# A change to a kernel

A Trainium2 kernel in raw Bass. Each change is traced through the code before it is run; then its result is given, and at the end why.

## The inputs

From the reference program:

~~~python
kernel_name = 'mk_decoder_postln_d1_seqx_r8_9555d8'
~~~

The reference program's inputs, by name, type and shape:

~~~text
x: float32 [4, 256, 256]
ctx_2048: float32 [4, 64, 256]
mask_BxS2_bk0: bool [4, 64]
L0_attn_Wq: float32 [256, 256]
L0_attn_Wk: float32 [256, 256]
L0_attn_Wv: float32 [256, 256]
L0_attn_Wo: float32 [256, 256]
L0_attn_gate: float32 [1, 16, 1, 1]
L0_xattn_norm_w: float32 [256]
L0_xattn_wq: float32 [256, 256]
L0_xattn_wk: float32 [256, 256]
L0_xattn_wv: float32 [256, 256]
L0_xattn_wo: float32 [256, 256]
L0_xattn_wg: float32 [256, 256]
L0_ffn_gate_w: float32 [64, 256]
L0_ffn_wg: float32 [64, 256, 96]
L0_ffn_wu: float32 [64, 256, 96]
L0_ffn_wd: float32 [64, 96, 256]
~~~

## The kernel

This version passes the check below. Parts that the changes do not touch are left out, as marked.

~~~python
from contextlib import ExitStack
import concourse.bass as bass
from concourse import mybir
import numpy as np
ALU = mybir.AluOpType
ACT = mybir.ActivationFunctionType
F32 = mybir.dt.float32
BF16 = mybir.dt.bfloat16
I32 = mybir.dt.int32
U8 = mybir.dt.uint8
AX = mybir.AxisListType
B, T, D = 4, 256, 256
P = 128
NT, NC = T // P, D // P
NH, HD = 16, 16
# ... lines 16 to 20 left out
E, TOPK, INNER, CAP = 64, 8, 96, 64
PAIRS = E // 2
RING = 7
# ... lines 24 to 27 left out
ROW = D + E + 1
NTOK = B * T
TILES = NTOK // P
ROWS = NTOK + CAP
# ... lines 32 to 34 left out
CHAINS = 3
# ... lines 36 to 38 left out
SPLIT_ROWS = 6 * HD
GRP = 8
W_NAMES = ("q", "k", "v", "o", "xq", "xg", "xo", "xk", "xv")
CONST = {}
_at = 0
for _n, _w in (("cos", T), ("sin", T), ("ident", P), ("head_of_row", HC), ("xhead_of_row", HC),
               ("half_of_row", 2), ("key", NT), ("dump", 1), ("place_of_row", NH), ("later", P),
               ("base_slot", E)):
    CONST[_n] = slice(_at, _at + _w)
    _at += _w
CONST_W = _at
PARAM_W = NH + NC
def build(nc, x_tok, x_feat, weights, router, params, ctx_feat, mask_row, mask_col, consts,
          wgu, wd, out):
    with ExitStack() as ctx:
# ... lines 54 to 71 left out
        con = sb("con", [P, CONST_W])
# ... lines 73 to 77 left out
        cos, sin, ident = (con[:, CONST[n]] for n in ("cos", "sin", "ident"))
# ... lines 79 to 83 left out
        qk = carve([2, NC, T])
        parts = carve([2, 3, NC, T], BF16)
        rest = rot_b
# ... lines 87 to 95 left out
        r_lin = sb("r_lin", [P, NT, NH])
# ... lines 97 to 104 left out
        mv = sb("mv", [P, NT, 2])
# ... lines 106 to 108 left out
        shift = sb("shift", [P, 3, NT])
# ... lines 110 to 113 left out
        ctx_sb = carve([NC, B, 2, MEM], of="middle")
        maskr = sb("maskr", [1, B, MEM], U8)
        maskc = sb("maskc", [P, B], U8)
        maskf = sb("maskf", [P, B])
        mbias = sb("mbias", [1, B, HC, MEM], BF16)
        ones_row = sb("ones_row", [1, P], BF16)
        xk_f = carve([NC, B, MEM], of="middle")
        xk_blk = carve([NC, HC, MEM], of="middle")
        xv_m = carve([B, NH, HD], of="middle")
        xv_blk = carve([B, NH // 2, 2, HD], of="middle")
# ... lines 124 to 143 left out
        ones_sq = sb("ones_sq", [P, P], BF16)
# ... lines 145 to 153 left out
        zeros = sb("zeros", [P, ROW])
# ... lines 155 to 168 left out
        gu_sb = sb("gu_sb", [P, RING, 2, NC, 2, INNER])
        wd_sb = sb("wd_sb", [INNER, RING, 2, D])
# ... lines 171 to 174 left out
        MID_FROM, MID_TO = RING + LATE, RING + LATE + MID
        def place(p):
            if RING <= p < RING + LATE:
                return late_gu[:, p - RING], late_wd[:, p - RING]
            if MID_FROM <= p < MID_TO:
                return mid_gu[:, p - MID_FROM], mid_wd[:, p - MID_FROM]
            r = p if p < RING else (p - LATE - MID) % RING
# ... lines 182 to 184 left out
        def loaded(p):
            if RING <= p < RING + LATE:
                g = (p - RING) // LATE_GRP
# ... lines 188 to 191 left out
            n = p if p < RING else p - LATE - MID
            return S["gu"][n % RING], 32 * (n // RING + 1)
        ACCS = 2 * CHAINS
# ... lines 195 to 199 left out
        fin_base = [32 * len(range(t, PAIRS - LATE - MID, RING)) if t < RING else 0 for t in range(TILES)]
# ... lines 201 to 216 left out
        acc_d = [nc.dram_tensor(f"acc_d{c}", [2 * ROWS, D], F32, kind="Internal").ap() for c in range(CHAINS)]
        PER = dict(
            xf_in=16, xt_in=16, qk_mm=1, v_mm=1, rot=2, rope=2, v_ev=1, high=1, rest_r=1, mid=1, low=1,
            op_in=16 * 2 * SPLIT_ROWS // HD, fmin=1, fexp=1, feat=1, kfeat_mm=1, kfeat_ev=1,
            mem_mm=1, memory=1, lin_mm=1, s1_mm=GRP, s1_max=GRP, nmax_hi=1, nmax_lo=1, nmax_mm=1, nmax_rows=2, nmax_rows2=2,
            s2_mm=GRP, s2_exp=GRP, av_mm=GRP // 2, att_ev=2, att_mm=1, r_lin=4, r_att=2, mix=2, mixed=1, mixed_mm=1, mixed_ev=1, o_mm=1,
            res1=1, stats=4, mv=4, var=4, rstd=2, shift=4, x1=2, x1_mm=1, x1_ev=1,
            xq_mm=1, xq_ev=1, gate_mm=1, gate_th=2, kblk=2, x_mm=2, xmax=2, xsub=2, xexp=2,
            xpt_mm=2, xpt_ev=2, xav_mm=2, rsum=NT + 2, rsum_mm=1, rsum_ev=1, xatt=1, xo_mm=1, ygate=1, res2=1,
            x2=2, x2_mm=1, x2_ev=1, lg_mm=1, lmax=1, lbias=1, eprob=2, top=2, tsum=1,
# ... lines 227 to 229 left out
        S = {n: ctx.enter_context(nc.semaphore(n)) for n in PER}
        for n in ("consts", "wqk_in", "wv_in", "w_in", "par_in", "ctx_in", "gates", "setup", "zeroed", "first_key", "vzero",
                  "zero_out", "maskf", "mbias", "xk_mm", "xk_ev", "xv_mm", "xv_ev", "xv_blk", "k_rows", "fold", "fold_mm",
# ... lines 233 to 236 left out
        S["gu"] = [ctx.enter_context(nc.semaphore(f"gu_in{r}")) for r in range(max(RING, TILES))]
        S["gath"] = [ctx.enter_context(nc.semaphore(f"gathered{r}")) for r in range(GRING)]
        S["late"] = [ctx.enter_context(nc.semaphore(f"late_in{r}")) for r in range(-(-LATE // LATE_GRP))]
        S["scat"] = [ctx.enter_context(nc.semaphore(f"scatter{c}")) for c in range(CHAINS)]
        SEEDED = dict(
            sync=("row_out", "op_in"), gpsimd=("low",), scalar=("eprob", "xexp", "res1"),
            vector=("x2", "feat", "nmax_lo", "ygate", "mix", "pval", "sel_sum"),
# ... lines 244 to 248 left out
        def need(eng, name, b, k=None):
            eng.wait_ge(S[name], b * PER[name] + (PER[name] if k is None else k) + BASE.get(name, 0))
            if eng is nc.sync:
                passed(eng, "passed")
# ... lines 253 to 256 left out
        def passed(eng, which="passed"):
            eng.sem_inc(S[which], 1)
        def pipelined(iteration, last_batch):
            iteration(None, None, 0)
            iteration(0, None, 1)
            for a in range(1, B - 1):
                iteration(a, a - 1, a + 1)
            iteration(B - 1, B - 2, None)
            last_batch(B - 1)
        def load_pair(eng, p):
            gu_p, wd_p = place(p)
            sem, _ = loaded(p)
            eng.dma_start(gu_p, wgu[p]).then_inc(sem, 16)
            eng.dma_start(wd_p, wd[p]).then_inc(sem, 16)
        block = ctx.enter_context(nc.Block())
        @block.sync
        def _(sp):
# ... lines 274 to 276 left out
            sp.dma_start(con[:], consts).then_inc(S["consts"], 16)
            sp.dma_start(w_sb["v"][:], weights[2]).then_inc(S["wv_in"], 16)
            sp.dma_start(ctx_sb[:], ctx_feat).then_inc(S["ctx_in"], 16)
            sp.dma_start(xt[:], x_tok[0]).then_inc(S["xt_in"], 16)
            for i, n in enumerate(W_NAMES[3:], 3):
                sp.dma_start(w_sb[n][:], weights[i]).then_inc(S["w_in"], 16)
            sp.dma_start(router_sb[:], router).then_inc(S["w_in"], 16)
            def iteration(a, b, c):
# ... lines 285 to 290 stand in the diff
                        need(sp, ready, c)
                        for op, w, parts_of in ((q_op, 0, PARTS_Q), (k_op, 1, PARTS_K)):
                            for n in range(SPLIT_ROWS // HD):
                                if parts_of[n] == part:
                                    sp.dma_start(op[n * HD:(n + 1) * HD].rearrange("d (h c) t -> d h (c t)", h=HC),
                                                 parts[:, w, part].rearrange("p c t -> p (c t)")).then_inc(S["op_in"], 16)
# ... lines 297 to 312 stand in the diff
                need(sp, "x2", b)
                sp.wait_ge(S["zero_out"], 16 * (1 + CHAINS))
                sp.dma_start(acc_d[0][0:2 * NTOK].rearrange("(b t p h) d -> b h p t d", t=NT, p=P, h=2)[b, 0],
                             rows[:, :, 0:D]).then_inc(S["row_out"], 16)
            def last_batch(b):
                need(sp, "res1", b)
                sp.dma_start(xt[:], x_tok[b + 1]).then_inc(S["xt_in"], 16)
                need(sp, "o_mm", b)
                for p in range(RING, RING + LATE):
                    load_pair(sp, p)
                rows_out(b, row_last)
            pipelined(iteration, last_batch)
            sp.wait_ge(S["xf_in"], 16 * (B + 1))
            sp.wait_ge(S["xt_in"], 16 * (B + 1))
            need(sp, "idx_slot", B - 1, NT)
            for p in range(MID_FROM, MID_TO):
# ... lines 329 to 331 left out
                load_pair(sp, p)
            def load_rows(p):
                sp.dma_start(gath(p), xin_d[p * P:(p + 1) * P]).then_inc(S["gath"][p % GRING], 16)
            need(sp, "slotted", B - 1)
# ... lines 336 to 338 left out
            for p in range(PAIRS):
# ... lines 340 to 343 left out
                if p in follows:
                    sp.wait_ge(S["wd_mm"], p + 1)
                    load_pair(sp, follows[p])
            sp.wait_ge(S["wd_mm"], PAIRS)
            for c in range(CHAINS):
                sp.wait_ge(S["scat"][c], 16 * len(range(c, PAIRS, CHAINS)))
            for t in range(TILES):
                for c in range(CHAINS):
                    sp.dma_start(fin[:, t, 2 * c:2 * c + 2, :],
                                 acc_d[c].rearrange("(r h) d -> r h d", h=2)[t * P:(t + 1) * P]).then_inc(S["gu"][t], 16)
            for t in range(TILES):
                sp.wait_ge(S["fout"], t + 1)
                sp.dma_start(out[t], fin[:, t, 0, :]).then_inc(S["stored"], 16)
            sp.wait_ge(S["stored"], 16 * TILES)
            sp.wait_ge(S["row_out"], 16 * B + 1)
# ... lines 359 to 371 stand in the diff
            pool.wait_ge(S["consts"], 16)
            nc.gpsimd.tensor_copy(zeros[:, D + E:ROW], con[:, CONST["dump"]]).then_inc(S["zeroed"], 1)
            def norm_scale(b, ln):
                need(pool, "mv", b, NT * ln)
                if ln == 2:
                    need(pool, "x1", b)
                else:
                    prev(pool, "x2", b)
# ... lines 380 to 386 left out
                need(pool, "var", b, 2 + ln)
                if ln == 1:
# ... lines 389 to 392 left out
                if b < B - 1:
                    nc.gpsimd.tensor_scalar(shift[:, 2], mv[:, :, 0], -1.0, None, ALU.mult).then_inc(S["shift"], 1)
                    need(pool, "rstd", b, ln)
                    need(pool, "shift", b, 2 * ln - 1)
                    nc.gpsimd.tensor_tensor(shift[:, ln - 1], shift[:, 2], rstd, ALU.mult).then_inc(S["shift"], 1)
            def context_keys(b):
                prev(pool, "x_mm", b)
                for n in range(NC):
                    nc.gpsimd.tensor_tensor(
                        xk_blk[:, n], xk_f[:, n, bass.ds(b, 1), :].broadcast_to([P, HC, MEM]),
                        con[:, CONST["xhead_of_row"]].unsqueeze(2).broadcast_to([P, HC, MEM]), ALU.mult
                    ).then_inc(S["kblk"], 1)
            def into_slots(b, idx, rows, tiles, ranks=range(TOPK)):
                for t in tiles:
                    for k in ranks:
                        nc.gpsimd.indirect_dma_start(
                            xin_d, bass.IndirectOffsetOnAxis(ap=idx[:, t, k:k + 1], axis=0), rows[:, t, :], None,
                            bounds_check=SLOTS - 1, oob_is_err=False).then_inc(S["slotted"], 16)
            def rows_ready(b):
                if b == 0:
                    pool.wait_ge(S["zero_out"], 16 * (1 + CHAINS))
                need(pool, "idx_slot", b)
                need(pool, "wrow", b)
                need(pool, "x2", b)
                need(pool, "keycol", b, 1)
            def iteration(a, b, c):
                if b is not None:
                    norm_scale(b, 1)
                    if b == 0:
                        pool.wait_ge(S["xk_ev"], 1)
                        pool.wait_ge(S["consts"], 16)
                        context_keys(b)
# ... lines 425 to 431 stand in the diff
                    nc.gpsimd.tensor_tensor(parts[:, :, 2], rest[:], parts[:, :, 1], ALU.subtract).then_inc(S["low"], 1)
                if b is not None:
                    context_keys(b + 1)
                    norm_scale(b, 2)
            def norm_scale_of(b, t):
                need(pool, "mv", b, NT + t + 1)
# ... lines 438 to 442 left out
            def last_batch(b):
# ... lines 444 to 451 left out
                for t in range(NT):
                    need(pool, "idx_slot", b, t + 1)
                    need(pool, "wrow", b, t + 1)
                    need(pool, "x2", b, t + 1)
# ... lines 456 to 458 left out
            pool.wait_ge(S["row_out"], 16 * B + 1)
            def scatter(p):
                pool.wait_ge(S["idx_out"], p + 1)
                pool.wait_ge(S["yw"], p + 1)
                if p >= CHAINS:
                    pool.wait_ge(S["scat"][p % CHAINS], 16 * (p // CHAINS))
                nc.gpsimd.indirect_dma_start(acc_d[p % CHAINS], bass.IndirectOffsetOnAxis(ap=idx_out[:, p:p + 1], axis=0),
                                             yw[:, p % YRING, :], None, bounds_check=2 * ROWS - 1, oob_is_err=True,
                                             compute_op=ALU.add).then_inc(S["scat"][p % CHAINS], 16)
# ... lines 468 to 475 left out
        def _(act):
# ... lines 477 to 483 left out
            act.wait_ge(S["consts"], 16)
            nc.scalar.activation(k_op[SPLIT_ROWS:P],
                                 con[SPLIT_ROWS:P, CONST["place_of_row"]].unsqueeze(2).broadcast_to([32, NH, T]),
                                 ACT.Copy).then_inc(S["k_rows"], 1)
            nc.scalar.activation(identb[:], ident, ACT.Copy).then_inc(S["k_rows"], 1)
            nc.scalar.activation(later[:], con[:, CONST["later"]], ACT.Copy).then_inc(S["k_rows"], 1)
            def setup():
                act.wait_ge(S["xk_mm"], 1)
                nc.scalar.activation(xk_f[:].rearrange("p c b m -> p (c b m)"), M[:, 0, :], ACT.Copy).then_inc(S["xk_ev"], 1)
            def iteration(a, b, c):
# ... lines 494 to 502 left out
                def high_part():
                    need(act, "rope", c)
                    prev(act, "op_in", c)
                    nc.scalar.activation(parts[:, :, 0], qk[:], ACT.Copy).then_inc(S["high"], 1)
                def middle_part():
                    need(act, "rest_r", c)
                    nc.scalar.activation(parts[:, :, 1], rest[:], ACT.Copy).then_inc(S["mid"], 1)
                def attention_moved(half):
                    need(act, "av_mm", a, 2 * (half + 1))
                    nc.scalar.activation(att_f[:, 2 * half:2 * half + 2].rearrange("p g t -> p (g t)"), O[:, half, :],
# ... lines 513 to 523 left out
                def normalized(ln, dst, x_sem):
                    need(act, "shift", b, 2 * ln)
                    for t in range(NT):
                        nc.scalar.activation(dst[:, t, 0:D], res[:, t], ACT.Identity, scale=rstd[:, t:t + 1],
                                             bias=shift[:, ln - 1, t:t + 1]).then_inc(S[x_sem], 1)
                def rows():
                    prev(act, "row_out", b)
                    if b >= 1:
                        need(act, "slotted", b - 1)
                    normalized(2, row, "x2")
                def memory_moved():
                    need(act, "lin_mm", a)
                    lin = O[:, :, 0:NH * HV].rearrange("p t (h v) -> p t h v", v=HV)
                    nc.scalar.activation(mix_a[:], lin[:, :, :, 0:HD], ACT.Copy).then_inc(S["r_lin"], 1)
                    nc.scalar.activation(r_lin[:], lin[:, :, :, HD], ACT.Copy).then_inc(S["r_lin"], 1)
# ... lines 539 to 544 stand in the diff
                    nc.scalar.activation(x2_f[:].rearrange("p c t -> p (c t)"), M[:, 0, :], ACT.Copy).then_inc(S["x2_ev"], 1)
                def router_exp():
                    need(act, "lbias", b)
                    need(act, "rstd", b)
                    for t in range(NT):
                        nc.scalar.activation(eprob[:, t], M[:, 1, t * E:(t + 1) * E], ACT.Exp,
                                             bias=lbias[:, t:t + 1], scale=nrm[:, 0, t:t + 1]).then_inc(S["eprob"], 1)
# ... lines 552 to 566 left out
                if a is not None:
                    need(act, "nmax_mm", a)
                    for i in range(2):
                        nc.scalar.activation(q_op[SPLIT_ROWS:P, 4 * i:4 * i + 4],
                                             SB[0:32, 0:512].bitcast(BF16)[:, 0:T].unsqueeze(1).broadcast_to([32, 4, T]),
# ... lines 572 to 580 left out
                    exp_group(3)
                if b is not None:
                    context_turned(1)
                if c is not None:
                    high_part()
                if a is not None:
                    exp_group(4)
# ... lines 588 to 595 stand in the diff
                    if b is not None:
                        weight_sums_moved()
                    exp_group(7)
                if c is not None:
                    middle_part()
                if a is not None:
# ... lines 602 to 608 stand in the diff
                    act.wait_ge(S["setup"], 6)
                    nc.scalar.activation(vaug[:, :, :, 0:HD], O[:, 0, :].rearrange("p (t h d) -> p t h d", t=NT, h=NH),
# ... lines 611 to 616 stand in the diff
                if a is not None:
                    need(act, "mixed_mm", a)
                    nc.scalar.activation(mixed_f[:].rearrange("p c t -> p (c t)"), SB[:, 0:512], ACT.Copy).then_inc(S["mixed_ev"], 1)
                if b is not None:
# ... lines 621 to 626 stand in the diff
                def moved(ready, dst, src, sem, t):
                    need(act, ready, b, t + 1)
                    nc.scalar.activation(dst[:, :, t * P:(t + 1) * P], by_feature(src), ACT.Copy).then_inc(S[sem], 1)
                def weights_exp(t):
                    need(act, "xsub", b, t + 1)
                    nc.scalar.activation(xp[:, t], xp[:, t], ACT.Exp, scale=nrm[:, 1, t:t + 1]).then_inc(S["xexp"], 1)
                def gate_tanh(t):
# ... lines 634 to 663 left out
            for i in range(PAIRS + 3):
# ... lines 665 to 676 left out
                if i >= 3:
                    p = i - 3
                    act.wait_ge(S["wd_mm"], p + 1)
                    if p >= YRING:
                        act.wait_ge(S["scat"][(p - YRING) % CHAINS], 16 * ((p - YRING) // CHAINS + 1))
# ... lines 682 to 688 left out
        def _(dve):
            seed(dve, SEEDED["vector"])
            dve.wait_ge(S["consts"], 16)
            nc.vector.tensor_copy(keycol[:], con[:, CONST["key"]]).then_inc(S["first_key"], 1)
            def setup():
                dve.wait_ge(S["gates"], 1)
                nc.vector.tensor_scalar(gate_tmp[:], gate_tmp[:], 1.0, None, ALU.add).then_inc(S["gates"], 1)
                dve.wait_ge(S["gates"], 2)
                nc.vector.reciprocal(gate_mem[:], gate_tmp[:]).then_inc(S["gates"], 1)
                dve.wait_ge(S["gates"], 3)
# ... lines 699 to 704 stand in the diff
                dve.wait_ge(S["maskf"], 1)
                for b in range(B):
                    if b % 2 == 0:
                        dve.wait_ge(S["xv_mm"], b // 2 + 1)
# ... lines 709 to 720 stand in the diff
                for w in ("xq", "xg"):
                    for c in range(NC):
                        nc.vector.tensor_scalar(w_sb[w][:, c], w_sb[w][:, c], par[:, NH + c:NH + c + 1], None, ALU.mult
                                                ).then_inc(S["fold"], 1)
            def centred():
                dve.wait_ge(S["fold"], 2 * NC)
                dve.wait_ge(S["fold_mm"], 1)
                for i, w in enumerate(("xq", "xg")):
                    nc.vector.tensor_tensor(w_sb[w][:], w_sb[w][:], M[:, 1, i * D:(i + 1) * D].unsqueeze(1).broadcast_to([P, NC, D]),
                                            ALU.subtract).then_inc(S["fold"], 1)
                nc.vector.tensor_tensor(router_sb[:], router_sb[:], M[:, 0, 0:E].unsqueeze(1).broadcast_to([P, NC, E]),
                                        ALU.subtract).then_inc(S["fold"], 1)
            def statistics(b, ln):
                need(dve, "res2" if ln == 2 else "o_mm", b)
                for t in range(NT):
                    nc.vector.bn_stats(stats[:, t], res[:, t] if ln == 2 else SB[:, 512 + t * D:512 + (t + 1) * D]
                                       ).then_inc(S["stats"], 1)
                need(dve, "stats", b, NT * ln)
                passed(dve, "passed")
                for t in range(NT):
                    nc.vector.bn_aggr(mv[:, t], stats[:, t]).then_inc(S["mv"], 1)
            def normalized(b, ln, dst, x_sem):
                need(dve, "mv", b, NT * ln)
                need(dve, "rstd", b, ln)
                for t in range(NT):
                    nc.vector.tensor_scalar(dst[:, t, 0:D], res[:, t], mv[:, t, 0:1], rstd[:, t:t + 1],
                                            ALU.subtract, ALU.mult).then_inc(S[x_sem], 1)
            def scores_less_max(a, b, t):
# ... lines 749 to 752 left out
                nc.vector.tensor_tensor(xp[:, t], sc, xmax[:, t].unsqueeze(2).broadcast_to([P, NH, MEM]),
                                        ALU.subtract).then_inc(S["xsub"], 1)
            def iteration(a, b, c):
# ... lines 756 to 760 left out
                def rotate():
# ... lines 762 to 764 left out
                    nc.vector.tensor_tensor(rot_a[:].rearrange("p a c t -> p (a c) t"), src,
                                            cos.unsqueeze(1).broadcast_to([P, 2 * NC, T]), ALU.mult).then_inc(S["rot"], 1)
                    nc.vector.tensor_tensor(rot_b[:].rearrange("p a c t -> p (a c) t"), src,
                                            sin.unsqueeze(1).broadcast_to([P, 2 * NC, T]), ALU.mult).then_inc(S["rot"], 1)
                    need(dve, "rot", c)
                    prev(dve, "low", c)
                    nc.vector.tensor_tensor(qk[:, :, 0], rot_a[:, :, 0], rot_b[:, :, 1], ALU.subtract).then_inc(S["rope"], 1)
# ... lines 772 to 777 stand in the diff
                    nc.vector.scalar_tensor_tensor(feat[:].rearrange("p a c t -> p (a c t)"),
                                                   qk[:].rearrange("p a c t -> p (a c t)"), 0.0,
                                                   rot_a[:].rearrange("p a c t -> p (a c t)"), ALU.max, ALU.add
                                                   ).then_inc(S["feat"], 1)
                def memory_heads():
                    need(dve, "mem_mm", c)
                    nc.vector.tensor_tensor(
                        memory[:].rearrange("p c (h v) -> p c h v", v=HV),
                        O[:, 0, 0:NC * HC * HV].rearrange("p (c h v) -> p c h v", c=NC, h=HC),
                        con[:, CONST["head_of_row"]].unsqueeze(1).unsqueeze(3).broadcast_to([P, NC, HC, HV]), ALU.mult
                    ).then_inc(S["memory"], 1)
                def memory_out():
                    need(dve, "r_lin", a, 2)
                    nc.vector.reciprocal(r_lin[:], r_lin[:]).then_inc(S["r_lin"], 1)
                    need(dve, "r_lin", a, 3)
                    nc.vector.tensor_tensor(r_lin[:], r_lin[:], gate_mem[:].unsqueeze(1).broadcast_to([P, NT, NH]),
                                            ALU.mult).then_inc(S["r_lin"], 1)
                    need(dve, "r_lin", a)
                    nc.vector.tensor_tensor(mix_a[:], mix_a[:], r_lin[:].unsqueeze(3).broadcast_to([P, NT, NH, HD]),
                                            ALU.mult).then_inc(S["mix"], 1)
                def weight_sum(t):
# ... lines 799 to 801 left out
                    if t == NT - 1:
# ... lines 803 to 805 left out
                        nc.vector.tensor_scalar(rsum_w[:], rsum[:].unsqueeze(3).broadcast_to([P, NT, NH, HD]), 1.0, None, ALU.mult
# ... lines 807 to 822 left out
                def rows():
                    prev(dve, "row_out", b)
                    if b >= 1:
                        need(dve, "slotted", b - 1)
                    dve.wait_ge(S["first_key"], 1)
                    nc.vector.tensor_copy(row[:, :, D + E], keycol[:]).then_inc(S["keycol"], 1)
# ... lines 829 to 858 left out
                def slots():
# ... lines 860 to 864 left out
                    nc.vector.scalar_tensor_tensor(place_val[:], pos.rearrange("p (t e) -> p t e", t=NT), -1.0,
                                                   con[:, CONST["base_slot"]].unsqueeze(1).broadcast_to([P, NT, E]),
# ... lines 867 to 875 left out
                def mix():
# ... lines 877 to 880 left out
                    nc.vector.tensor_tensor(r_att[:], r_att[:], gate_att[:].unsqueeze(1).broadcast_to([P, NT, NH]),
                                            ALU.mult).then_inc(S["r_att"], 1)
                    need(dve, "r_att", a)
                    nc.vector.tensor_tensor(mix_b[:], att[:, :, :, 0:HD], r_att[:].unsqueeze(3).broadcast_to([P, NT, NH, HD]),
# ... lines 885 to 893 left out
                if a is not None:
# ... lines 895 to 900 left out
                    nc.vector.tensor_tensor(nmax_parts[:, :, 1, :], by_t, nmax_parts[:, :, 0, :], ALU.subtract
                                            ).then_inc(S["nmax_lo"], 1)
                    need(dve, "nmax_mm", a)
                    for i in range(2, 4):
                        nc.vector.tensor_copy(q_op[SPLIT_ROWS:P, 4 * i:4 * i + 4],
                                              SB[0:32, 512:1024].bitcast(BF16)[:, 0:T].unsqueeze(1).broadcast_to([32, 4, T])
                                              ).then_inc(S["nmax_rows2"], 1)
                if b is not None:
# ... lines 909 to 921 stand in the diff
                    context_out()
                    second_norm()
                if c is not None and a is None:
                    setup()
                if a is not None:
                    mix()
                if b is not None:
                    router_max()
                    rows()
                    route()
                if a is not None:
                    statistics(a, 1)
                if b is not None:
                    slots()
                if c is not None:
# ... lines 937 to 943 stand in the diff
                    sc = scores_of(t).rearrange("p a c -> p (a c)").rearrange("p (h m) -> p h m", m=MEM)
                    nc.vector.tensor_reduce(xmax[:, t], sc, AX.X, ALU.max).then_inc(S["xmax"], 1)
                    need(dve, "xmax", b, t + 1)
                    nc.vector.tensor_tensor(xp[:, t], sc, xmax[:, t].unsqueeze(2).broadcast_to([P, NH, MEM]),
                                            ALU.subtract).then_inc(S["xsub"], 1)
                def weight_sum(t):
# ... lines 950 to 952 left out
                def weight_scale(t):
# ... lines 954 to 956 left out
                    nc.vector.tensor_scalar(rsum_w[:, t], rsum[:, t].unsqueeze(2).broadcast_to([P, NH, HD]), 1.0, None, ALU.mult
# ... lines 958 to 974 left out
                def router_max(t):
# ... lines 976 to 982 left out
                    nc.vector.tensor_scalar(row_last[:, t, 0:D], res[:, t], mv[:, t, 0:1], rstd[:, t:t + 1],
                                            ALU.subtract, ALU.mult).then_inc(S["x2"], 1)
# ... lines 985 to 999 left out
                def slots(t):
# ... lines 1001 to 1003 left out
                    nc.vector.scalar_tensor_tensor(place_val[:, t], pos, -1.0, con[:, CONST["base_slot"]], ALU.mult, ALU.add
# ... lines 1005 to 1035 left out
            half = con[:, CONST["half_of_row"]][:, 1:2]
            for i in range(PAIRS + 1):
                if i < PAIRS:
                    p = i
                    dve.wait_ge(S["gath"][p % GRING], 16 * (p // GRING + 1))
                    nc.vector.tensor_scalar(idx_out[:, p:p + 1], gath(p)[:, D + E:ROW], half, None, ALU.add
# ... lines 1042 to 1059 left out
            def halves_added(t):
                dve.wait_ge(S["gu"][t], fin_base[t] + 16 * CHAINS)
# ... lines 1062 to 1091 left out
        def _(pe):
            seed(pe, SEEDED["tensor"])
            def mm(o, l, r, start=True, stop=True):
                return nc.tensor.matmul(o, l, r, start=start, stop=stop)
            def setup():
                pe.wait_ge(S["ctx_in"], 48)
                pe.wait_ge(S["w_in"], 16 * 7)
                project_ctx = [(o, c) for o in range(NC) for c in range(NC)]
                for o, c in project_ctx:
# ... lines 1101 to 1111 stand in the diff
                pe.wait_ge(S["xk_ev"], 1)
                for c in range(NC):
                    mm(M[:, 0, 0:E], mean_of[:], router_sb[:, c], c == 0, c == NC - 1)
                pe.wait_ge(S["fold"], 2 * NC)
                for i, w in enumerate(("xq", "xg")):
                    for c in range(NC):
                        m = mm(M[:, 1, i * D:(i + 1) * D], mean_of[:], w_sb[w][:, c], c == 0, c == NC - 1)
                m.then_inc(S["fold_mm"], 1)
# ... lines 1120 to 1136 left out
            def masked_scores(dst, b, t):
                for half in range(2):
                    mm(dst[:, half, :], ones_row[:], mbias[:, bass.ds(b, 1)].rearrange("o b h m -> o (b h m)"), True, False)
                for n in range(NC):
                    for half in range(2):
                        rows = slice(half * P // 2, (half + 1) * P // 2)
                        heads = slice(half * HC // 2, (half + 1) * HC // 2)
                        i = mm(dst[:, half, n * 256:(n + 1) * 256], xq_f[rows, n, t * P:(t + 1) * P],
                               xk_blk[rows, n, heads].rearrange("p h m -> p (h m)"), False, n == NC - 1)
                return i
            def spare_products(n, bank):
                for _ in range(n):
                    mm(M[:, bank, :], ones_sq[:], ones_sq[:].unsqueeze(1).broadcast_to([P, 4, P]))
            def iteration(a, b, c):
                def first(g):
                    if g == 0:
                        need(pe, "op_in", a)
                        prev(pe, "mix", a)
                    if g == 1:
# ... lines 1156 to 1158 left out
                        if b is None:
                            pe.wait_ge(S["xv_ev"], B)
# ... lines 1161 to 1192 left out
                def weighted(q):
                    if q == 0:
                        need(pe, "r_lin", a, 2)
# ... lines 1196 to 1203 left out
                def attention_turned(half):
                    need(pe, "att_ev", a, half + 1)
                    if half == 0:
                        need(pe, "s2_exp", a, GRP - 1)
                    for t in range(NT):
                        for n in (2 * half, 2 * half + 1):
                            i = nc.tensor.transpose(SA[:, t * 512 + n * P:t * 512 + (n + 1) * P], att_f[:, n, t * P:(t + 1) * P], ident)
                    return i
                def queries():
                    need(pe, "xf_in", c)
                    if a is not None:
                        need(pe, "r_lin", a, 2)
# ... lines 1216 to 1225 left out
                def key_features():
# ... lines 1227 to 1229 left out
                    if a is None:
                        pe.wait_ge(S["consts"], 16)
# ... lines 1232 to 1267 left out
                def context_weighted(n):
                    need(pe, "xpt_ev", b)
                    for r in range(HG):
                        j = n * HG + r
                        i = mm(M[r * VW:(r + 1) * VW, 0, n * T:(n + 1) * T], xv_blk[:, bass.ds(b, 1), j].rearrange("p b e v -> p (b e v)"),
# ... lines 1273 to 1295 left out
                def slot_counts():
# ... lines 1297 to 1299 left out
                    for t in range(NT):
                        dst = M[:, 1, 256 + t * E:256 + (t + 1) * E]
                        mm(dst, later[:], sel[:, t], True, False)
                        if t == 1:
                            mm(dst, ones_sq[:], sel[:, 0], False, False)
                        mm(dst, ones_sq[:], sel_sum[:, 0], False, False)
                        i = mm(dst, ones_sq[:], sel_sum[:, 1], False, True)
                    i.then_inc(S["pos_mm"], 1)
                if a is not None:
                    first(0)
                    first(1)
                    if b is not None:
                        prev(pe, "eprob", b)
# ... lines 1313 to 1320 stand in the diff
                    pe.wait_ge(S["mbias"], 1)
                    pe.wait_ge(S["xv_blk"], 2)
                    pe.wait_ge(S["fold"], 2 * NC + 3)
                    need(pe, "res1", b)
                    turn(M[:, 0, :], res).then_inc(S["x1_mm"], 1)
                if a is not None:
                    if b is not None:
                        spare_products(7, 1)
# ... lines 1329 to 1344 left out
                if b is not None:
                    if a is not None:
                        need(pe, "r_lin", a, 2)
# ... lines 1348 to 1355 left out
                    second(0)
                    second(1)
                if c is not None:
                    keys_of_self()
                if a is not None:
                    second(2)
                if b is not None:
# ... lines 1363 to 1368 stand in the diff
                    weighted(0)
                    second(4)
                    second(5)
                    weighted(1)
                    second(6)
                    second(7)
                if b is not None:
# ... lines 1376 to 1388 left out
                if c is not None and a is None:
                    values()
                    setup()
# ... lines 1392 to 1404 left out
                        for n in range(NC):
                            i = mm(SB[:, 512 + t * D:512 + (t + 1) * D], mixed_f[:, n, t * P:(t + 1) * P], w_sb["o"][:, n], False,
                                   t == NT - 1 and n == NC - 1)
                    i.then_inc(S["o_mm"], 1)
                if b is not None:
                    slot_counts()
                if c is not None:
# ... lines 1412 to 1418 stand in the diff
                    for n in range(NC):
                        i = nc.tensor.transpose(dst[:, n * P:(n + 1) * P], src[:, t, n * P:(n + 1) * P], ident)
                    i.then_inc(S[sem], 1)
                def queries(t):
                    need(pe, "x1_ev", b, t + 1)
                    for o in range(NC):
# ... lines 1425 to 1444 left out
                def weighted(t):
                    need(pe, "xpt_ev", b, t + 1)
                    for n in range(NC):
                        for r in range(HG):
                            j = n * HG + r
                            i = mm(work_of(t)[r * VW:(r + 1) * VW, 1, n * P:(n + 1) * P],
                                   xv_blk[:, bass.ds(b, 1), j].rearrange("p b e v -> p (b e v)"), xp_t[:, t, pair_of(n, r), :])
# ... lines 1452 to 1467 left out
                def slot_counts(t):
# ... lines 1469 to 1471 left out
                    if t == 1:
                        mm(dst, ones_sq[:], sel[:, 0], False, False)
                    mm(dst, ones_sq[:], sel_sum[:, 0], False, False)
                    mm(dst, ones_sq[:], sel_sum[:, 1], False, True).then_inc(S["pos_mm"], 1)
# ... lines 1476 to 1494 left out
                weight_sums_turned(1)
                turned("res2", scores_of(0)[:, 0], res, "x2_mm", 0)
                context_out(1)
                router_scores(0)
                turned("res2", scores_of(1)[:, 0], res, "x2_mm", 1)
                router_scores(1)
# ... lines 1501 to 1506 stand in the diff
                if i < PAIRS:
                    pe.wait_ge(S["gath"][i % GRING], 16 * (i // GRING + 1))
                    if i >= 2:
                        pe.wait_ge(S["xin"], i - 1)
                    for c in range(NC):
                        m = nc.tensor.transpose(O[:, i % 2, c * P:(c + 1) * P], gath(i)[:, c * P:(c + 1) * P], ident)
# ... lines 1513 to 1542 left out
_IN = ["x_tok", "x_feat", "weights", "router", "params", "ctx_feat", "mask_row", "mask_col", "consts",
       "wgu", "wd"]
def lay_out(i):
# ... lines 1546 to 1548 left out
    a = {"x_tok": x.reshape(B + 1, NT, P, D).transpose(0, 2, 1, 3),
         "x_feat": x.transpose(0, 2, 1).reshape(B + 1, NC, P, T).transpose(0, 2, 1, 3)}
# ... lines 1551 to 1557 left out
    gate = np.broadcast_to(np.asarray(i["L0_attn_gate"]).reshape(1, NH), (P, NH))
    a["params"] = np.concatenate([gate, np.asarray(i["L0_xattn_norm_w"]).reshape(NC, P).T], 1)
    c = np.asarray(i["ctx_2048"]).transpose(2, 0, 1).reshape(NC, P, B, 1, MEM).transpose(1, 0, 2, 3, 4)
    a["ctx_feat"] = np.broadcast_to(c, (P, NC, B, 2, MEM))
# ... lines 1562 to 1564 left out
    con = np.zeros((P, CONST_W), f)
# ... lines 1566 to 1568 left out
    con[:, CONST["cos"]], con[:, CONST["sin"]] = np.cos(ang), np.sin(ang)
    con[:, CONST["ident"]] = np.eye(P)
    con[:, CONST["head_of_row"]] = p % HC == np.arange(HC)
    con[:, CONST["xhead_of_row"]] = p // HD == np.arange(HC)
    con[:, CONST["half_of_row"]] = p // MEM == np.arange(2)
    con[:, CONST["key"]] = 2 * (np.arange(NT) * P + p)
    con[:, CONST["dump"]] = 2 * (NTOK + p % CAP)
    con[:, CONST["later"]] = np.arange(P)[None, :] > p
    con[:, CONST["base_slot"]] = SLOTS - CAP * np.arange(E)
    a["consts"] = con
    con[:, CONST["place_of_row"]] = p % NH == np.arange(NH)
# ... lines 1580 to 1583 left out
def kernel(**inputs):
# ... lines 1585 to 1592 left out
    return r.results[0]["out"].reshape(B, T, D)
~~~

## The check

Each version is built for the chip and then run in the instruction-level simulator with its race detector on. The run must end, and the outputs must be finite and agree with the reference within bounds. A version can fail by a data race, a semaphore race, a deadlock, NaN or inf, wrong values, a read of memory that it has not written, or a refusal by the build. The simulator fills memory that was never written with NaN and refuses most reads of bytes that still belong to an earlier tile. The race detector takes semaphore waits and drains, with what follows from them, as order. Queue order serves between TensorE's matmuls and transposes, except in the row-tile case below; on another engine it does not order a compute instruction's write after an earlier compute instruction's read, whatever the distance. It also counts as data races, when nothing orders them, two engines on one PSUM bank and 32-partition quadrant, reads included; two matmuls from different row tiles of one tiling mode into one bank and quadrant; and two Pool instructions in which different Q7 cores both read or both write the same 16 partitions, the cores being counted from each operand's start partition. A wait on an engine's compute instruction covers its earlier compute instructions. Most reads of SBUF or PSUM bytes last written under another tensor's name are refused, padding included.

## Change 1, to the kernel above

~~~diff
--- before.py
+++ after.py
@@ -285,6 +285,14 @@
                 if b is not None:
                     need(sp, "res1", b)
                     sp.dma_start(xt[:], x_tok[b + 1]).then_inc(S["xt_in"], 16)
+                if a == 1:
+                    need(sp, "r_lin", a, 2)
+                    for p in range(RING):
+                        load_pair(sp, p)
+                    for n in range(CHAINS):
+                        sp.dma_start(acc_d[n].rearrange("(p r) d -> p r d", p=P),
+                                     zeros[:, 0:D].unsqueeze(1).broadcast_to([P, 2 * ROWS // P, D])
+                                     ).then_inc(S["zero_out"], 16)
                 if c is not None:
                     prev(sp, "s2_mm", c)
                     for part, ready in enumerate(("high", "mid", "low")):
@@ -297,16 +305,10 @@
                     need(sp, "v_mm", c)
                     sp.dma_start(xf[:], x_feat[c + 1]).then_inc(S["xf_in"], 16)
                     if a is None:
+                        need(sp, "op_in", c)
                         sp.wait_ge(S["zeroed"], 2)
                         sp.dma_start(xin_d.rearrange("(p s) r -> s p r", s=P),
                                      zeros[:].unsqueeze(1).broadcast_to([P, PAIRS, ROW])).then_inc(S["zero_out"], 16)
-                        for n in range(CHAINS):
-                            sp.dma_start(acc_d[n].rearrange("(p r) d -> p r d", p=P),
-                                         zeros[:, 0:D].unsqueeze(1).broadcast_to([P, 2 * ROWS // P, D])
-                                         ).then_inc(S["zero_out"], 16)
-                if a is not None and b is None:
-                    for p in range(RING):
-                        load_pair(sp, p)
                 if b is not None:
                     rows_out(b, row)
             def rows_out(b, rows):
@@ -359,13 +361,13 @@
         @block.gpsimd
         def _(pool):
             seed(pool, SEEDED["gpsimd"])
+            nc.gpsimd.memset(ones_sq[:], 1.0).then_inc(S["setup"], 1)
             nc.gpsimd.memset(zeros[:], 0.0).then_inc(S["zeroed"], 1)
             nc.gpsimd.memset(mhalf[:], -0.5).then_inc(S["setup"], 1)
             nc.gpsimd.memset(vaug[:], 0.0).then_inc(S["vzero"], 1)
             pool.wait_ge(S["vzero"], 1)
             nc.gpsimd.memset(vaug[:, :, :, HD:HV], 1.0).then_inc(S["setup"], 1)
             nc.gpsimd.memset(ones_row[:], 1.0).then_inc(S["setup"], 1)
-            nc.gpsimd.memset(ones_sq[:], 1.0).then_inc(S["setup"], 1)
             nc.gpsimd.memset(sel_sum[:], 0.0).then_inc(S["setup"], 1)
             nc.gpsimd.memset(mean_of[:], 1.0 / D).then_inc(S["setup"], 1)
             pool.wait_ge(S["zeroed"], 1)
@@ -425,7 +427,15 @@
                     if b >= 1:
                         rows_ready(b - 1)
                         into_slots(b - 1, idx_slot, row, range(NT))
-                if c is not None:
+                if a is None:
+                    pool.wait_ge(S["consts"], 16)
+                    pool.wait_ge(S["xv_ev"], B)
+                    for e in range(2):
+                        nc.gpsimd.tensor_scalar(
+                            xv_blk[:, :, :, e, :].rearrange("p b j v -> p (b j) v"),
+                            xv_m[:].rearrange("p b (j e) v -> p (b j) e v", e=2)[:, :, e, :],
+                            con[:, CONST["half_of_row"]][:, e:e + 1], None, ALU.mult).then_inc(S["xv_blk"], 1)
+                if c is not None and a is not None:
                     need(pool, "high", c)
                     nc.gpsimd.tensor_tensor(rest[:], qk[:], parts[:, :, 0], ALU.subtract).then_inc(S["rest_r"], 1)
                     need(pool, "mid", c)
@@ -539,6 +549,8 @@
                 def residual_moved():
                     need(act, "o_mm", a)
                     need(act, "stats", a, NT)
+                    if b is not None:
+                        need(act, "x2", b)
                     nc.scalar.activation(res[:].rearrange("p t d -> p (t d)"), SB[:, 512:1024], ACT.Copy).then_inc(S["res1"], 1)
                 def router_rows():
                     need(act, "x2_mm", b)
@@ -588,8 +600,6 @@
                     exp_group(5)
                 if c is not None:
                     features_exp()
-                    if a is None:
-                        setup()
                 if a is not None:
                     exp_group(6)
                     attention_moved(0)
@@ -602,7 +612,6 @@
                     attention_moved(1)
                 if b is not None:
                     router_rows()
-                    rows()
                 def values():
                     need(act, "v_mm", c)
                     prev(act, "av_mm", c)
@@ -611,6 +620,7 @@
                                          ACT.Copy).then_inc(S["v_ev"], 1)
                 if c is not None and a is None:
                     values()
+                    setup()
                 if c is not None:
                     need(act, "kfeat_mm", c)
                     nc.scalar.activation(kfeat_tok[:].rearrange("p t d -> p (t d)"), O[:, 1, :], ACT.Copy).then_inc(S["kfeat_ev"], 1)
@@ -621,6 +631,8 @@
                     router_exp()
                 if a is not None and c is not None:
                     values()
+                if b is not None:
+                    rows()
                 if a is not None:
                     residual_moved()
             def last_batch(b):
@@ -699,6 +711,7 @@
                 nc.vector.tensor_scalar(gate_att[:], gate_mem[:], -1.0, 1.0, ALU.mult, ALU.add).then_inc(S["gates"], 1)
                 dve.wait_ge(S["ctx_in"], 48)
                 nc.vector.tensor_copy(maskf[:], maskc[:]).then_inc(S["maskf"], 1)
+            def mask_bias():
                 nc.vector.tensor_scalar(mbias[:], maskr[:].unsqueeze(2).broadcast_to([1, B, HC, MEM]), -1.0, -NEG,
                                         ALU.add, ALU.mult).then_inc(S["mbias"], 1)
             def setup_values():
@@ -709,12 +722,6 @@
                     nc.vector.tensor_scalar(xv_m[:, b],
                                             SB[:, b * D:(b + 1) * D].rearrange("p (h d) -> p h d", h=NH),
                                             maskf[:, b:b + 1], None, ALU.mult).then_inc(S["xv_ev"], 1)
-                dve.wait_ge(S["xv_ev"], B)
-                for e in range(2):
-                    nc.vector.tensor_scalar(
-                        xv_blk[:, :, :, e, :].rearrange("p b j v -> p (b j) v"),
-                        xv_m[:].rearrange("p b (j e) v -> p (b j) e v", e=2)[:, :, e, :],
-                        con[:, CONST["half_of_row"]][:, e:e + 1], None, ALU.mult).then_inc(S["xv_blk"], 1)
             def scaled():
                 dve.wait_ge(S["w_in"], 16 * 7)
                 dve.wait_ge(S["par_in"], 16)
@@ -772,6 +779,12 @@
                     nc.vector.tensor_tensor(qk[:, :, 1], rot_a[:, :, 1], rot_b[:, :, 0], ALU.add).then_inc(S["rope"], 1)
                     need(dve, "rope", c)
                     nc.vector.tensor_scalar(rot_a[:], qk[:], 0.0, None, ALU.min).then_inc(S["fmin"], 1)
+                def rest_of_parts():
+                    need(dve, "high", c)
+                    nc.vector.tensor_tensor(rest[:], qk[:], parts[:, :, 0], ALU.subtract).then_inc(S["rest_r"], 1)
+                def low_part():
+                    need(dve, "mid", c)
+                    nc.vector.tensor_tensor(parts[:, :, 2], rest[:], parts[:, :, 1], ALU.subtract).then_inc(S["low"], 1)
                 def features():
                     need(dve, "fexp", c)
                     prev(dve, "lin_mm", c)
@@ -909,13 +922,20 @@
                     scores_less_max(a, b, 1)
                     weight_sum(0)
                 if a is not None and b is None:
-                    centred()
+                    scaled()
+                    mask_bias()
                 if c is not None:
                     rotate()
                 if b is not None:
                     weight_sum(1)
                 if c is not None:
+                    if a is None:
+                        rest_of_parts()
                     features()
+                    if a is None:
+                        low_part()
+                if a is not None and b is None:
+                    centred()
                 if a is not None:
                     memory_out()
                 if b is not None:
@@ -937,7 +957,6 @@
                     memory_heads()
                 if b is None and a is None:
                     setup_values()
-                    scaled()
             def last_batch(b):
                 def less_max(t):
                     need(dve, "x_mm", b, t + 1)
@@ -1101,11 +1120,11 @@
                     i = mm(M[:, 0, o * 256:(o + 1) * 256], w_sb["xk"][:, c, o * P:(o + 1) * P], ctx_sb[:, c, :, 0, :],
                            c == 0, c == NC - 1)
                 i.then_inc(S["xk_mm"], 1)
-                for b in range(B):
+            def context_values(half):
+                for b in (2 * half, 2 * half + 1):
                     for c in range(NC):
                         i = mm(SB[:, b * D:(b + 1) * D], ctx_sb[:, c, b], w_sb["xv"][:, c], c == 0, c == NC - 1)
-                    if b % 2:
-                        i.then_inc(S["xv_mm"], 1)
+                i.then_inc(S["xv_mm"], 1)
             def folded():
                 pe.wait_ge(S["setup"], 6)
                 pe.wait_ge(S["w_in"], 16 * 7)
@@ -1313,8 +1332,6 @@
                         prev(pe, "pval", b)
                         spare_products(3, 1)
                     first(2)
-                if a is not None and b is None:
-                    folded()
                 if b is not None:
                     pe.wait_ge(S["setup"], 6)
                     pe.wait_ge(S["xk_ev"], 1)
@@ -1363,6 +1380,8 @@
                     context_turned(0)
                 if a is not None:
                     second(3)
+                if a is not None and b is None:
+                    folded()
                 if b is not None:
                     context_turned(1)
                 if a is not None:
@@ -1412,7 +1431,11 @@
                     memory_products()
                     if b is not None:
                         spare_products(9, 0)
+                    if a is None:
+                        context_values(0)
                     memory_read()
+                    if a is None:
+                        context_values(1)
             def last_batch(b):
                 def turned(ready, dst, src, sem, t):
                     need(pe, ready, b, t + 1)
@@ -1501,6 +1524,8 @@
                 prev(pe, "sel_sum", b)
                 slot_counts(0)
                 slot_counts(1)
+            pe.wait_ge(S["setup"], 1)
+            spare_products(9, 0)
             pe.wait_ge(S["wqk_in"], 32)
             pipelined(iteration, last_batch)
             for i in range(PAIRS + 3):
~~~

### Trace

1. The hunks, in order.
 - SP: the `load_pair` calls for the first `RING` pairs and the `acc_d` zeroing move to `a == 1`, behind `r_lin`. Buffers: `gu_sb`, `wd_sb`, `acc_d`; semaphores `gu` and `zero_out`.
 - SP: `need(sp, "op_in", c)` now precedes the `xin_d` zeroing, and the old load/zero block is gone.
 - Pool: the `ones_sq` memset moves first (`setup`).
 - Pool: the two `xv_blk` products come here; `rest` and `low` are skipped when `a is None`.
 - ACT: `residual_moved` waits for `x2`; `setup()` goes after `values()`; `rows()` moves from after `router_rows()` to after `router_exp()` and `values()`.
 - DVE: `mask_bias` is split off, and the `xv_blk` products leave.
 - DVE: `rest_of_parts` and `low_part` serve batch 0; `scaled`, `mask_bias` and `centred` move within iteration (0, None, 1).
 - PE: `context_values(half)` is split around `memory_read`; `folded` goes after `second(3)`; nine spare products go at the start, into `M[:, 0]`.

2. Does the SP block deadlock? It runs in iteration (1, 0, 2). `need(sp, "r_lin", 1, 2)` needs ACT's `memory_moved`, which waits for `lin_mm` of batch 1. The PE's `memory_read` is in the `c` branch, so it belongs to the previous iteration. Batch 1's `op_in` DMAs were also issued one iteration earlier. Zeroing then gives 16 + 3*16 = 64 = `16 * (1 + CHAINS)`. Both waiters, `rows_out(0)` later in this SP iteration and Pool's `rows_ready(0)` in the next Pool iteration, can be met. No cycle is visible.

3. Is `need(sp, "op_in", 0)` reachable? Two operands with six pieces each make 12 DMAs, and 12*16 = 192 = `16 * 2 * SPLIT_ROWS // HD`. All are issued before the wait, so it closes.

4. Does `setup` still reach 6? The memsets are `ones_sq`, `mhalf`, `vaug` ones, `ones_row`, `sel_sum` and `mean_of`: six. The wait for 1 is met first by `ones_sq`, and a wait on an engine's compute instruction covers its earlier compute instructions. The spare products read only `ones_sq` and write `M` bank 0, which the PE itself next overwrites with `xk` using `c == 0` as start. Closed.

5. Batch 0 on DVE: `rest` is `rot_b`. `need(dve, "rope", c)` completes both readers of `rot_b` before `rest_of_parts` writes it. ACT's order is high, `features_exp`, middle; DVE's is rest, `features` (waits `fexp`), low (waits `mid`). There is no cycle. `low` now has increments from the Pool seed, DVE, then Pool. DVE's `prev(dve, "low", 0)` precedes its own increment. Pool's for batch 1 follows `high` 1, which follows `op_in` 0, which follows SP's wait for `low` 0. Closed.

6. Can batch 1's `rot_b` write pass batch 0's `low_part` read? The PE's `first(0)` has `need(pe, "op_in", a)` before batch 1's queries, and `op_in` 0 follows `low` 0. The start of `rotate` is left out, but its source is the PE's product, so the order reaches DVE through it.

7. Context values: halves 0 and 1 write `SB` columns 0:512 and 512:1024, separate banks. DVE reads half 0 after `xv_mm` 1 and half 1 after `xv_mm` 2. `memory_heads()` is before `setup_values()`, so `memory_read` is not caught behind DVE. Pool waits `xv_ev` >= 4 before reading `xv_m`; the products are SBUF to SBUF with a [P, 1] scalar and start on the same partition. The PE waits `xv_blk` >= 2 before use. Closed.

8. `folded` waits for `fold` 2*NC from `scaled`, which DVE does before `rotate`. `centred` waits for `fold_mm` after `features`. The features need ACT past group 5, and the PE can reach it because `folded` does not wait for `centred`. `M` bank 1 is rewritten by spare products in the next iteration; by then DVE's `mix`, later than `centred`, has been waited for on the way to `mixed_mm`. The increments total 2*NC + 3. No fault appears in the printed lines.

9. ACT's `rows()` move: is `res` safe? `normalized(2, row, "x2")` reads `res`; `residual_moved` overwrites it. The new `need(act, "x2", b)` orders the same-engine write after the read. SP and Pool users of `row` wait for `x2` as well. Closed for `res` and `row`.

10. What else did the old position order? Pool's `norm_scale(b, 2)` runs `tensor_scalar(shift[:, 2], mv[:, :, 0], -1.0, ...)` for b < 3, reading `mv`. In the same iteration DVE runs `statistics(a, 1)`, ending in `bn_aggr(mv[:, t], ...)`, which writes the same `mv`. Which wait puts that write after Pool's read?

11. In the old order for (1, 0, 2): ACT's `rows()` did `need(act, "shift", 0, 4)`, which covers Pool's `mv` read, and wrote `x2`. Then came ACT's `mixed_ev`, after the PE's `mixed_mm`. The PE's output product feeds `o_mm`, and DVE's `statistics(1, 1)` begins with `need(dve, "o_mm", 1)`. That is a complete chain: `mv` read, `shift`, ACT, `mixed_ev`, `o_mm`, `mv` write.

12. In the new order ACT issues `router_rows`, `mixed_ev`, `router_exp`, `values()` and only then `rows()`. `mixed_ev` no longer follows the wait for `shift` 4. `o_mm` 1 therefore says nothing about batch 0's second `shift`. The new `x2` wait stands only before `residual_moved`, and `statistics(1, 1)` reads `SB`, not `res`, so it does not wait for `res1`.

13. Does `eprob` close it? `router_exp` has `need(act, "rstd", b)`, and DVE's routing precedes `statistics`. In Pool's code the `mv` read is followed by `need(pool, "rstd", b, ln)`, so it is issued without waiting for `rstd`. The producer of `rstd` is in lines left out. If Pool writes it before the printed negation, waiting for `rstd` covers only instructions up to that one, not the following `mv` read. The Trainium skill ("GPSIMD Engine Reference") says the Pool cores proceed independently and that completion gates whatever waits on the instruction's semaphore, so the reader's own increment, or a later one, is required.

14. Other DVE waits before it: `rows()` waits for `row_out`, `slotted` and `first_key`; `statistics` waits for `o_mm` and `stats`. None concerns `shift`. Parts of `router_max`, `route` and `mix` are left out; a wait there on `x2` or `shift` would be needed, and no printed line needs one. The next `prev(pool, "x2", b)` in `norm_scale` protects Pool's later writes, not DVE's `mv` write.

15. `rstd` and `shift` themselves: Pool's next writes, for batch b + 1, come after `prev(pool, "x2", b)`, so ACT's late reads are safe. The lost order is limited to `mv`.

16. Weighing: the moved loads, the semaphore handovers, the PSUM banks and the new Pool products close. The move of `rows()` removes the chain of step 11 from Pool's read of `mv` to DVE's next `bn_aggr`. The first exposure is iteration (1, 0, 2), and a detector based on waits would report it even if timing keeps the accesses apart. The forecast is a data race on `mv`, with the reserve that unprinted routing lines could hold a covering wait.

Verdict before the run: it fails with a data race (chance of passing: 32 in 100).

### Result

The version failed with a data race.

~~~text
RaceCondition: Single-core race (core 0)
WRITE(mv) without proper synchronization with prior op READ(mv) which is Pool instruction #33, but this WRITE is only synchronized with Pool instructions through #32.
Prior Instruction I-447 :  PL TensorScalarPtr out=[dt.float32@shift_set+4:[[6, 128], [1, 2]]] in=[dt.float32@mv_set:[[4, 128], [2, 2]], -1] op0=AluOpType.mult reverse0=False op1=AluOpType.bypass reverse1=False apply_transpose=False is_tensor_scalar_addr=False is_scalar_tensor_tensor=False is_tensor_tensor_scan=False negate_second_output=False  update:S[shift]++1
Current Instruction I-1835 : DVE BNStatsAggregate out=[dt.float32@mv_set:[[4, 128], [1, 2]]] in=[dt.float32@stats_set:[[12, 128], [1, 6]]]  update:S[mv]++1
~~~

## Trying a fix

Steps 10 to 12 found it: `WRITE(mv)`, DVE I-1835, is a `bn_aggr`; `READ(mv)`, Pool #33 (I-447), is the `shift[:, 2]` negation, and DVE's order reaches only #32. Moving `rows()` set it off. DVE must wait for that negation's own increment, `shift` 3, before `statistics(a, 1)`.

~~~diff
--- before.py
+++ after.py
@@ -951,4 +951,6 @@
                     route()
                 if a is not None:
+                    if b is not None:
+                        need(dve, "shift", b, 3)
                     statistics(a, 1)
                 if b is not None:
~~~

The third `shift` increment of batch b belongs to the negation, so `bn_aggr` then follows the read. The fourth waits for the third, so the handover is safe. Pool's second `norm_scale` asks nothing of `statistics(a, 1)`, and the old chain already held DVE behind it, so a cycle is unlikely. The remaining risk is another order lost with `rows()` or in left-out lines, hidden by this first report. Chance of passing: 77 in 100.

The patched version passed the check.

The run confirms that the added wait closes the reported race, and shows no second fault behind it; the patched version was not run on a chip. The patch cures the fault and keeps every line of the change. The negation's own increment is the least count that serves, not the only one: a wait for `shift` 4 or for the batch's `x2` would cover the read too. The wait stands before all of `statistics(a, 1)`, although only `bn_aggr` needs it, so it gives up the overlap of both `bn_stats` with Pool's read. No hunk was tested alone.

## Why change 1 failed

A write needs a wait that covers the earlier read on another engine. Before the change, ACT's own wait for the full `shift` count, in `rows()` ahead of the `mixed_ev` copy, supplied it through the PE.

The Trainium skill ("Trainium Architecture — The Big Picture") says engines synchronize only through semaphores, so a chip lacks this order too. A late Pool read would take the next batch's mean. Whether timing exposes it was not tested.

The trace in hindsight. The forecast before the run was right, and steps 10 to 12 decided it. Step 13's point that a wait on an instruction before the read does not cover it agrees with the message; that the last covered Pool instruction is the `rstd` producer is likely, its line being left out.

Step 1 is wrong in one particular: only `centred` moves within iteration (0, None, 1), while `scaled` and the `mbias` product now in `mask_bias` came from iteration (None, None, 0). The forecast does not rest on it.

Steps 6, 8, 13 and 14 leaned on left-out lines. The result settles the doubt over a hidden `shift` or `x2` wait in DVE's routing: none covered the read. The patched version's pass shows no fault in the simulator from the moved loads and handovers.

To carry over. When a block that waits on a semaphore is moved later on its engine, list the waits it made and find every access, read or write, on any engine, that was ordered through instructions formerly issued after it, including buffers the block itself does not touch, such as `mv` here.
